# A change to a kernel

A Trainium2 kernel in raw Bass. Each change is traced through the code before it is run; then its result is given, and at the end why.

## The inputs

From the reference program:

~~~python
kernel_name = 'mk_seq_preln_d1_jaxref_r4_0fe826'
_drawn_inputs = setup_inputs
def setup_inputs(seed: int=0):
    np.random.seed(seed)
    _w = jnp.asarray
    def _L0_attn_setup():
        import jax, jax.numpy as jnp
        import numpy as np
        N_HEADS = 16
        key = jax.random.key(seed)
        ks = jax.random.split(key, 6)
        B, C, E = (2, 512, 256)
        s = 1.0 / np.sqrt(E)
        return {'x': jax.random.normal(ks[0], (B, C, E), jnp.float32), 'Wq': jax.random.normal(ks[1], (E, E), jnp.float32) * s, 'Wk': jax.random.normal(ks[2], (E, E), jnp.float32) * s, 'Wv': jax.random.normal(ks[3], (E, E), jnp.float32) * s, 'Wo': jax.random.normal(ks[4], (E, E), jnp.float32) * s, 'bo': jnp.zeros((E,), jnp.float32)}
    _L0_attn_in = _L0_attn_setup()
    def _L0_ffn_setup():
        import jax, jax.numpy as jnp
        import numpy as np
        BLOCK_SIZE = 32
        FP6_E2M3_MAX = 7.5
        def _build_fp6_e2m3_grid():
            vals = set()
            for bits in range(64):
                s = bits >> 5 & 1
                e = bits >> 3 & 3
                m = bits & 7
                v = m / 8.0 if e == 0 else (1.0 + m / 8.0) * 2.0 ** (e - 1)
                vals.add(-v if s else v)
            return np.array(sorted(vals), dtype=np.float32)
        _GRID = jnp.asarray(_build_fp6_e2m3_grid())
        def _nearest_on_grid(x, grid):
            idx = jnp.clip(jnp.searchsorted(grid, x), 0, grid.shape[0] - 1)
            idx_lo = jnp.maximum(idx - 1, 0)
            v_hi = grid[idx]
            v_lo = grid[idx_lo]
            return jnp.where(jnp.abs(x - v_lo) <= jnp.abs(x - v_hi), v_lo, v_hi)
        def _mx_quantize(t, eps=1e-30):
            rows, K = t.shape
            blocks = t.reshape(rows, K // BLOCK_SIZE, BLOCK_SIZE)
            scales = jnp.maximum(jnp.max(jnp.abs(blocks), axis=-1) / FP6_E2M3_MAX, eps)
            q = _nearest_on_grid(blocks / scales[..., None], _GRID)
            return (q, scales)
        key = jax.random.key(seed)
        k1, k2, k3 = jax.random.split(key, 3)
        x = jax.random.normal(k1, (8, 2048, 256), dtype=jnp.float32)
        weight = jax.random.normal(k2, (256, 256), dtype=jnp.float32) * 0.02
        bias = jax.random.normal(k3, (256,), dtype=jnp.float32) * 0.02
        return {'x': x, 'weight': weight, 'bias': bias}
    _L0_ffn_in = _L0_ffn_setup()
    _d = {'L0_attn_x': _L0_attn_in['x'], 'L0_attn_Wq': _L0_attn_in['Wq'], 'L0_attn_Wk': _L0_attn_in['Wk'], 'L0_attn_Wv': _L0_attn_in['Wv'], 'L0_attn_Wo': _L0_attn_in['Wo'], 'L0_attn_bo': _L0_attn_in['bo'], 'L0_ffn_weight': _L0_ffn_in['weight'], 'L0_ffn_bias': _L0_ffn_in['bias']}
    _x0 = _d['L0_attn_x']
    _d['L0_attn_x'] = jax.random.normal(jax.random.fold_in(jax.random.key(seed), 1), (4, 2048, 256), dtype=_x0.dtype)
    del _x0
    return _d
def setup_inputs(seed=0):
    import zlib
    import numpy as np
    out = dict(_drawn_inputs(seed))
    spreads = {'L0_attn_bo': (0.0, 0.1)}
    factors = {'L0_ffn_bias': 2.938}
    for name, (base, spread) in spreads.items():
        noise = np.random.default_rng([zlib.crc32(name.encode()), seed]).standard_normal(out[name].shape)
        drawn = base * np.exp(spread * noise) if base else spread * noise
        out[name] = jnp.asarray(drawn.astype(out[name].dtype))
    for name, factor in factors.items():
        out[name] = (out[name] * factor).astype(out[name].dtype)
    return out
~~~

## The kernel

This version passes the check below. Parts that the changes do not touch are left out, as marked.

~~~python
import concourse.bass as bass
from concourse import mybir
from contextlib import ExitStack
F32 = mybir.dt.float32
BF16 = mybir.dt.bfloat16
I32 = mybir.dt.int32
ALU = mybir.AluOpType
ACT = mybir.ActivationFunctionType
AX = mybir.AxisListType
P = 128
B, C, E = 4, 2048, 256
H, D = 16, 16
HG = 4
NG = B * H // HG
CHUNK = 512
NCH = B * C // CHUNK
TILES = CHUNK // P
QC = C // CHUNK
KB = C // P
EH = E // P
LEVELS = 3
ROWS = 6 * D
VW = D + 1
SCALE = 1.0 / float(E) ** 0.5
EPS = 1e-5
MASKED = -1e38
LOWEST = -3e38
BLOCK = 32
FP6_MAX = 7.5
MIN_SCALE = 1e-30
ROUND = 1.5 * 2.0 ** 20
EXPONENT = 0x7F800000
QC_ORDER = list(range(QC - 1, 1, -1)) + [0, 1]
def key_blocks(qc):
    diagonal, full = [TILES * qc + j for j in range(TILES)], list(range(TILES * qc))
    mixed = []
    for kb in diagonal:
        mixed += [kb] + full[:1]
        full = full[1:]
    return mixed + full
STEPS = [(qc, kb) for qc in QC_ORDER for kb in key_blocks(qc)]
NS = len(STEPS)
STARTS = [s for s in range(NS) if s == 0 or STEPS[s][0] != STEPS[s - 1][0]]
ENDS = [s - 1 for s in STARTS[1:]] + [NS - 1]
DIAGONAL = [s for s, (qc, kb) in enumerate(STEPS) if kb >= TILES * qc]
NPROBS = 4
COPY_LAG = 2
TURN_LAG = 4
PIECES = [(t, c) for c in reversed(range(QC)) for t in range(TILES * c, KB)]
NP = len(PIECES)
KQ_DMAS = 12
MAX_FIRST, MAX_LAST = 0, 36
MAX_ROWS_STEP = 37
RING = 3
def ring_bank(u, n):
    return (n + u) % RING
def heads_before(u, n, heads):
    if u or n >= RING:
        return n - RING + 1
    return max(m - heads + 1 for m in range(heads) if ring_bank(1, m) in [ring_bank(0, k) for k in range(n + 1)])
def step_width(s):
    qc, kb = STEPS[s]
    return CHUNK - max(kb - TILES * qc, 0) * P
def piece_width(n4):
    t, c = PIECES[n4 // HG]
    return CHUNK if c < t // TILES else (t % TILES + 1) * P
def first_of_chunk(n4):
    t, c = PIECES[n4 // HG]
    return n4 % HG == 0 and t == TILES * c
def spread_pieces():
    room = [step_width(s) if MAX_FIRST <= s <= MAX_LAST else 0 for s in range(NS)]
    cost = [piece_width(n4) + 64 for n4 in range(NP * HG)]
    at, done, n4 = [], 0, 0
    for s in range(NS):
        limit = sum(room[:s + 1]) / sum(room) * sum(cost)
        mine = []
        while n4 < NP * HG and done + cost[n4] / 2 <= limit and room[s]:
            mine.append(n4)
            done += cost[n4]
            n4 += 1
        at.append(mine)
    assert n4 == NP * HG
    return at
PIECES_AT = spread_pieces()
def layer_kernel(nc, x, wq, wk, wv, wo, bo, wf, bf, out):
    qk_scratch = nc.dram_tensor("qk_scratch", [2, LEVELS, E, B * C], BF16, kind="Internal").ap()
    v_scratch = nc.dram_tensor("v_scratch", [B, QC, H // HG, P, TILES * HG * VW], F32, kind="Internal").ap()
    ctx_scratch = nc.dram_tensor("ctx_scratch", [B, QC, H // HG, P, TILES * HG * D], F32, kind="Internal").ap()
    x_dram = x.rearrange("b (n j p) e -> (b n) p j e", p=P, j=TILES)
    out_dram = out.rearrange("b (n j p) e -> (b n) p j e", p=P, j=TILES)
    with ExitStack() as stack:
        def sbuf(name, shape, dt=F32):
            return stack.enter_context(nc.sbuf_tensor(name, [P] + shape, dt))
        def sem(name):
            return stack.enter_context(nc.semaphore(name))
        ident = sbuf("ident", [P])
# ... lines 97 to 99 left out
        eps = sbuf("eps", [1])
# ... lines 101 to 103 left out
        w_o = sbuf("w_o", [EH, E])
        w_f = sbuf("w_f", [EH, E])
        w_fT = sbuf("w_fT", [EH, E])
        bias_o = sbuf("bias_o", [E])
        bias_f = sbuf("bias_f", [E])
        ones_row = sbuf("ones_row", [P])
        x_in = [sbuf(f"x_in{u}", [TILES, E]) for u in range(2)]
        stats = sbuf("stats", [TILES, 6])
        moments = sbuf("moments", [TILES, 2])
        deviation = sbuf("deviation", [TILES])
        inv_dev = sbuf("inv_dev", [TILES])
        ARENA = 16 * 1024
        arena = sbuf("arena", [ARENA])
        taken = [0]
        def view(n):
            a = taken[0]
            taken[0] += n
            assert taken[0] <= ARENA
            return arena[:, a:a + n]
# ... lines 123 to 144 left out
        ctx_in = [view(TILES * E).rearrange("p (j e) -> p j e", j=TILES) for u in range(2)]
        ctxT = view(EH * CHUNK).rearrange("p (e n) -> p e n", e=EH)
        xdT = view(EH * CHUNK).rearrange("p (e n) -> p e n", e=EH)
        x_mid = [view(TILES * E).rearrange("p (j e) -> p j e", j=TILES) for u in range(2)]
        xn2 = [view(TILES * E) for u in range(2)]
        hi_round = [view(TILES * E) for u in range(2)]
        even_sum = [view(TILES * E) for u in range(2)]
        lo_round = view(TILES * E)
        odd_sum = view(TILES * E)
        xd = [view(TILES * E).rearrange("p (j e) -> p j e", j=TILES) for u in range(2)]
        y_out = [probs[u][:, 0:TILES * E // CHUNK, :].rearrange("p a (j e) -> p (a j) e", e=E) for u in range(2)]
        NB = TILES * E // BLOCK
# ... lines 157 to 159 left out
        psum = stack.enter_context(nc.psum_tensor("psum", [P, 8, CHUNK], F32))
# ... lines 161 to 163 left out
        turned_ctx, turned_xd, attn_pair, ffn_pair = psum[:, 0:2, :], psum[:, 2:4, :], psum[:, 4:6, :], bank[6:8]
# ... lines 165 to 192 left out
        rows_turned = sem("rows_turned")
        rows_ready = sem("rows_ready")
        scores_ready = sem("scores_ready")
        probs_ready = sem("probs_ready")
        probs_masked = sem("probs_masked")
        values_done = sem("values_done")
        acc_copied = sem("acc_copied")
        acc_turned = sem("acc_turned")
        ctx_ready = sem("ctx_ready")
        den_inverted = sem("den_inverted")
        ctx_stored = [sem(f"ctx_stored{u}") for u in range(2)]
        x_again = [sem(f"x_again{u}") for u in range(2)]
        ctx_loaded = [sem(f"ctx_loaded{u}") for u in range(2)]
        ctx_turned = sem("ctx_turned")
        ctxT_ready = sem("ctxT_ready")
        attn_ready = sem("attn_ready")
        mid_x_ready = sem("mid_x_ready")
        var2_ready = sem("var2_ready")
        dev2_ready = sem("dev2_ready")
        round_ready = sem("round_ready")
        even_ready = sem("even_ready")
        odd_shifted = sem("odd_shifted")
        odd_ready = sem("odd_ready")
        grid_ready = sem("grid_ready")
        xd_ready = sem("xd_ready")
        xd_turned = sem("xd_turned")
        xdT_ready = sem("xdT_ready")
        ffn_ready = sem("ffn_ready")
        y_ready = sem("y_ready")
        y_stored = [sem(f"y_stored{u}") for u in range(2)]
# ... lines 223 to 226 left out
        NW = 7
        started = [(values_done, NPROBS - 1), (acc_copied, 1), (acc_turned, 1), (ctx_ready, 1), (y_ready, 1), (ffn_ready, 1),
                   (xdT_ready, 1)]
        for u in range(2):
            started += [(qk_stored[u], 16), (v_stored[u], 16), (ctx_stored[u], 16), (y_stored[u], 16)]
        unit = {semaphore.name: n for semaphore, n in started}
        def done(eng, semaphore, value):
            eng.wait_ge(semaphore, value + unit[semaphore.name])
        def wait_alone(eng, semaphore, value):
            eng.wait_ge(semaphore, value)
            eng.sem_inc(waits_passed, 1)
        def done_alone(eng, semaphore, value):
            wait_alone(eng, semaphore, value + unit[semaphore.name])
        def chunk_steps(eng, step, deep, peeled=0, between=lambda k: None):
            peeled = max(peeled, (deep - 1) + (deep - 1) % 2)
            for k in range(peeled):
                step(*((k - d, (k - d) // 2, (k - d) % 2) if k >= d else None for d in range(deep)))
                between(k)
            if peeled < NCH:
                with eng.Fori(0, (NCH - peeled) // 2) as i:
                    for k in (peeled, peeled + 1):
                        step(*((i * 2 + k - d, i + (k - d) // 2, (k - d) % 2) for d in range(deep)))
            for k in range(NCH, NCH + deep - 1):
                step(*((k - d, (k - d) // 2, (k - d) % 2) if k - d < NCH else None for d in range(deep)))
        def before_first(g):
            return isinstance(g, int) and g < 0
        def first_use(chunk):
            return isinstance(chunk[1], int) and chunk[1] == 0
        def steps(eng, step, finish):
            for p in range(TURN_LAG):
                step(-1, -1, 1, NS + p, 2)
            with eng.Fori(0, NG // 2 - 1) as i:
                for u in range(2):
                    for p in range(TURN_LAG, NS + TURN_LAG):
                        step(i * 2 + u, i, u, p, 2)
            half = NG // 2 - 1
            for p in range(TURN_LAG, NS + TURN_LAG):
                step(2 * half, half, 0, p, 1)
            for p in range(TURN_LAG, NS):
                step(2 * half + 1, half, 1, p, 0)
            finish(NG - 1)
        def groups(eng, body):
            with eng.Fori(0, NG // 2 - 1) as i:
                body(i * 2, i, 0, False, False)
                body(i * 2 + 1, i, 1, False, False)
            i = NG // 2 - 1
            body(2 * i, i, 0, True, False)
            body(2 * i + 1, i, 1, True, True)
        @block.sync
        def _(sp):
            for semaphore, n in started:
                sp.sem_inc(semaphore, n)
            def load_weights():
                for w_sb, w in ((w_q, wq), (w_k, wk), (w_v, wv), (w_o, wo)):
                    sp.dma_start(w_sb[:, :, :], w.rearrange("(e p) n -> p e n", p=P)).then_inc(weights_loaded, 16)
                sp.dma_start(w_f[:, :, :], wf.rearrange("(e p) n -> p e n", p=P)).then_inc(weights_loaded, 16)
                sp.dma_start(bias_o[0:1, :], bo.rearrange("(a n) -> a n", a=1)).then_inc(weights_loaded, 16)
                sp.dma_start(bias_f[0:1, :], bf.rearrange("(a n) -> a n", a=1)).then_inc(weights_loaded, 16)
            def load_store(new, middle, old):
                if new:
                    n, half, u = new
# ... lines 288 to 305 left out
            K_STACK = ((0, 3, 0, 1), (3, 2, 0, 1), (5, 1, 0, 1))
            Q_STACK = ((0, 3, 0, 0), (3, 2, 1, 0), (5, 1, 2, 0))
            def load_rows(g, half, u, c):
                batch_tokens = (g // QC) * C + c * CHUNK
                head_row = (g % QC) * HG * D
                for which, rows, stack_ in ((0, q_rows, Q_STACK), (1, k_rows, K_STACK)):
                    for first, count, part, step in stack_:
                        for r in range(count):
                            src = qk_scratch[which, part + step * r, bass.ds(head_row, HG * D),
                                             bass.ds(batch_tokens, CHUNK)]
                            sp.dma_start(
                                rows[u][(first + r) * D:(first + r + 1) * D, :, c * CHUNK:(c + 1) * CHUNK],
                                src.rearrange("(h r) n -> r h n", h=HG)).then_inc(kq_loaded[u][c], 16)
            def load_values(g, u):
                sp.dma_start(v_in[u][:, :, :].rearrange("p (c j) d -> p c (j d)", c=QC),
                             v_scratch[bass.ds(g // QC, 1), :, bass.ds(g % QC, 1), :, :]
                             .rearrange("a c g p n -> (a g p) c n")).then_inc(v_loaded[u], 16)
            def load_max_rows(u):
                for l in range(LEVELS):
                    src = max_rows[(l % 2) * 64:(l % 2) * 64 + HG * KB, l // 2, :]
                    sp.dma_start(q_rows[u][ROWS + l:ROWS + l + 1, :, :].rearrange("o h (t n) -> o (h t) n", n=P),
                                 src).then_inc(row_loaded[u], 16)
            def first_group(k):
                c = FIRST_ROWS_STEP + QC - 1 - k
                if 0 <= c < QC:
                    if c == QC - 1:
                        for u in range(2):
                            done_alone(sp, qk_stored[u], 64 * QC // 2)
                            done_alone(sp, v_stored[u], 16 * QC // 2)
                    load_rows(0, 0, 0, c)
                if c == 0:
                    load_values(0, 0)
            FIRST_ROWS_STEP = QC + 2
            chunk_steps(sp, load_store, 3, FIRST_ROWS_STEP + QC, first_group)
            for u in range(2):
                done_alone(sp, qk_stored[u], 64 * NCH // 2)
                done_alone(sp, v_stored[u], 16 * NCH // 2)
            for c in reversed(range(QC)):
                load_rows(1, 0, 1, c)
            load_values(1, 1)
            wait_alone(sp, rows_ready, 1)
            load_max_rows(0)
            def feed(g, half, u, last_pair, last):
                def refill(c, step):
                    if not last_pair:
                        wait_alone(sp, scores_ready, (g * NS + step + 1) * HG)
                        load_rows(g + 2, half + 1, u, c)
                def store_ctx(j):
                    done_alone(sp, ctx_ready, g * QC + j + 1)
                    sp.dma_start(
                        ctx_scratch[bass.ds(g // QC, 1), QC_ORDER[j], bass.ds(g % QC, 1), :, :]
                        .rearrange("a g p n -> (a g p) n"),
                        ctx_out[j % 2][:, :, :, :].rearrange("p j h d -> p (j h d)")).then_inc(ctx_stored[j % 2], 16)
                refill(3, ENDS[0])
                store_ctx(0)
                refill(2, ENDS[1])
                store_ctx(1)
                store_ctx(2)
                if not last:
                    wait_alone(sp, rows_ready, g + 2)
                    wait_alone(sp, scores_ready, g * NS * HG + 1)
                    load_max_rows(1 - u)
                refill(1, ENDS[3])
                refill(0, ENDS[3])
                if not last_pair:
                    done_alone(sp, values_done, g * NS + NS + 1)
                    load_values(g + 2, u)
                store_ctx(3)
            groups(sp, feed)
            for u in range(2):
                done_alone(sp, ctx_stored[u], 16 * NG * QC // 2)
            def load_store_c(new, middle, old, oldest):
                if new:
                    n, half, u = new
                    if not first_use(new):
                        wait_alone(sp, ctx_turned, n - 1)
                    for g in range(H // HG):
                        src = ctx_scratch.rearrange("b c g p n -> (b c) g p n")[bass.ds(n, 1), g, :, :]
                        sp.dma_start(ctx_in[u][:, :, g * HG * D:(g + 1) * HG * D],
                                     src.rearrange("a p (j n) -> (a p) j n", j=TILES)).then_inc(ctx_loaded[u], 16)
                    if not first_use(new):
                        wait_alone(sp, mid_x_ready, n - 1)
                    sp.dma_start(x_in[u][:, :, :], x_dram[bass.ds(n, 1), :, :, :].rearrange("a p j e -> (a p) j e")
                                 ).then_inc(x_again[u], 16)
                if oldest:
                    n, half, u = oldest
                    done_alone(sp, y_ready, n + 1)
                    sp.dma_start(out_dram[bass.ds(n, 1), :, :, :].rearrange("a p j e -> (a p) j e"), y_out[u]
                                 ).then_inc(y_stored[u], 16)
            chunk_steps(sp, load_store_c, 4)
            for u in range(2):
                done_alone(sp, y_stored[u], 16 * NCH // 2)
        @block.gpsimd
        def _(pool):
            nc.gpsimd.memset(ident[:, :], 0.0)
            nc.gpsimd.memset(maskb[:, :], 0.0)
            nc.gpsimd.memset(identb[:, :], 0.0).then_inc(const_step, 1)
            pool.wait_ge(const_step, 1)
            for m in (ident, identb):
                nc.gpsimd.affine_select(out=m[:, :], in_=m[:, :], compare_op=ALU.not_equal, fill=1.0, base=0,
                                        pattern=[[-1, P]], channel_multiplier=1)
            nc.gpsimd.affine_select(out=maskb[:, :], in_=maskb[:, :], compare_op=ALU.is_ge, fill=MASKED, base=0,
                                    pattern=[[-1, P]], channel_multiplier=1).then_inc(consts_ready, 1)
            def low_parts(new, old):
                if old:
                    n, half, u = old
                    for m in range(4):
                        pool.wait_ge(mid_ready, n * 4 + m + 1)
                        nc.gpsimd.tensor_tensor(out=parts[u][m][:, 2, :], in0=rest[m], in1=parts[u][m][:, 1, :],
                                                op=ALU.subtract).then_inc(low_ready, 1)
            chunk_steps(pool, low_parts, 2)
            pool.wait_ge(low_ready, 4 * NCH)
            for u in range(2):
                nc.gpsimd.memset(k_rows[u][ROWS:ROWS + LEVELS, :, :], 1.0).then_inc(one_rows_ready, 1)
                pool.wait_ge(one_rows_ready, u + 1)
            def mask(g, half, u, last_pair, last):
                for d, s in enumerate(DIAGONAL):
                    qc, kb = STEPS[s]
                    j = kb - TILES * qc
                    wait_alone(pool, probs_ready, (g * NS + s) * HG + HG)
                    tri = probs[s % NPROBS][:, :, j * P:(j + 1) * P]
                    nc.gpsimd.affine_select(out=tri, in_=tri, compare_op=ALU.is_ge, fill=0.0, base=0,
                                            pattern=[[0, HG], [1, P]], channel_multiplier=-1
                                            ).then_inc(probs_masked, 1)
            groups(pool, mask)
            done(pool, values_done, NG * NS + 1)
            pool.wait_ge(weights_loaded, 16 * NW)
            def elementwise(new, middle, old):
                if middle:
                    n, half, u = middle
                    pool.wait_ge(round_ready, n + 1)
                    nc.gpsimd.tensor_tensor(out=odd_sum, in0=xn2[u], in1=hi_round[u], op=ALU.add
                                            ).then_inc(odd_shifted, 1)
                    pool.wait_ge(odd_shifted, n + 1)
                    nc.gpsimd.tensor_tensor(out=odd_sum, in0=odd_sum, in1=hi_round[u], op=ALU.subtract
                                            ).then_inc(odd_ready, 1)
                    pool.wait_ge(grid_ready, n + 1)
                    if not first_use(middle):
                        pool.wait_ge(xd_turned, n - 1)
                    nc.gpsimd.tensor_tensor(
                        out=xd[u].rearrange("p j (a b) -> p (j a) b", b=BLOCK),
                        in0=even_sum[u].rearrange("p (a b) -> p a b", b=BLOCK),
                        in1=block_scale[u][:, :, None].broadcast_to([P, NB, BLOCK]), op=ALU.mult
                    ).then_inc(xd_ready, 1)
            chunk_steps(pool, elementwise, 3)
        @block.scalar
        def _(act):
            act.wait_ge(ones_ready, 1)
            def stage_a(new, old):
                def deviations():
                    n, half, u = new
                    act.wait_ge(var_ready, n + 1)
                    nc.scalar.activation(deviation[:, :], moments[:, :, 1], ACT.Sqrt, bias=eps[:, 0:1]
                                         ).then_inc(dev_ready, 1)
                def high(m):
                    n, half, u = old
                    act.wait_ge(proj_ready, n * 4 + m + 1)
                    done(act, qk_stored[u], half * 64)
                    nc.scalar.copy(parts[u][m][:, 0, :], proj_bank[m]).then_inc(high_ready, 1)
                def middle(m):
                    n, half, u = old
                    act.wait_ge(rest_ready, n * 4 + m + 1)
                    nc.scalar.copy(parts[u][m][:, 1, :], rest[m]).then_inc(mid_ready, 1)
                if old:
                    high(0)
# ... lines 471 to 480 left out
                if new:
                    n, half, u = new
                    act.wait_ge(xn_turned, n + 1)
                    nc.scalar.copy(xnT[u], turned_x).then_inc(xnT_ready, 1)
                if old:
                    n, half, u = old
                    for j in range(2):
                        act.wait_ge(v_ready, n * 2 + j + 1)
                        done(act, v_stored[u], half * 16)
                        nc.scalar.copy(
                            v_out[u][:, :, 2 * j:2 * j + 2, :, 0:D],
                            v_bank[j].rearrange("p (j g h d) -> p g j h d", j=2, g=H // HG, h=HG)
                        ).then_inc(v_copied, 1)
            chunk_steps(act, stage_a, 2)
            def copy_acc(cc, steps):
                done(act, values_done, steps + 1)
                done(act, acc_turned, cc)
                nc.scalar.copy(acc_sb[:, :], acc_bank).then_inc(acc_copied, 1)
            def stage_b(g, half, u, p, more):
                group, s, parity = (g, p, u) if p < NS else (g + 1, p - NS, 1 - u)
                a = CHUNK - step_width(s)
                done(act, values_done, group * NS + s - NPROBS + 2)
                for h in range(HG):
                    n = s * HG + h
                    act.wait_ge(scores_ready, group * NS * HG + n + 1)
                    nc.scalar.activation(probs[s % NPROBS][:, h, a:CHUNK], score_bank[ring_bank(parity, n)][:, a:CHUNK],
                                         ACT.Exp, scale=SCALE).then_inc(probs_ready, 1)
                for j, end in enumerate(ENDS):
                    if p == end + COPY_LAG and not before_first(g):
                        copy_acc(g * QC + j, g * NS + end + 1)
            steps(act, stage_b, lambda g: copy_acc(g * QC + QC - 1, g * NS + NS))
            def stage_c(new, middle, old):
                if new:
                    n, half, u = new
                    act.wait_ge(ctx_turned, n + 1)
                    act.wait_ge(attn_ready, n)
                    nc.scalar.copy(ctxT, turned_ctx).then_inc(ctxT_ready, 1)
                if middle:
                    n, half, u = middle
                    act.wait_ge(var2_ready, n + 1)
                    nc.scalar.activation(deviation[:, :], moments[:, :, 1], ACT.Sqrt, bias=eps[:, 0:1]
                                         ).then_inc(dev2_ready, 1)
                if old:
                    n, half, u = old
                    act.wait_ge(xd_turned, n + 1)
                    done(act, ffn_ready, n)
                    nc.scalar.copy(xdT, turned_xd).then_inc(xdT_ready, 1)
            chunk_steps(act, stage_c, 3)
        @block.vector
        def _(dve):
            nc.vector.memset(eps[:, :], EPS)
            for u in range(2):
                nc.vector.memset(v_out[u][:, :, :, :, D:VW], 1.0)
            nc.vector.memset(max_parts[:, :, :, :], LOWEST)
            nc.vector.memset(zerob[:, :], 0.0)
            nc.vector.memset(ones_row[0:1, :], 1.0).then_inc(ones_ready, 1)
            links = [0]
            def link(instruction):
                links[0] += 1
                instruction.then_inc(vchain, 1)
                dve.wait_ge(vchain, links[0])
            def chained(base, per, order):
                count = [0]
                def link_(instruction):
                    count[0] += 1
                    assert count[0] <= per
                    instruction.then_inc(vchain, 1)
                    dve.wait_ge(vchain, base + order * per + count[0])
                return link_
            def quantise(t, lo, hi, amax, scale, inv, blocks, link, link_hi):
                t3 = t.rearrange("p (a b) -> p a b", b=BLOCK)
                link(nc.vector.tensor_reduce(amax, t3, AX.X, ALU.max, apply_absolute_value=True))
                link(nc.vector.tensor_scalar(scale, amax, 1.0 / FP6_MAX, MIN_SCALE, ALU.mult, ALU.max))
                link(nc.vector.reciprocal(inv, scale))
                link(nc.vector.tensor_tensor(out=t3, in0=t3, in1=inv[:, :, None].broadcast_to([P, blocks, BLOCK]),
                                             op=ALU.mult))
                link(nc.vector.tensor_scalar(lo.bitcast(I32), t.bitcast(I32), EXPONENT, None, ALU.bitwise_and))
                link_hi(nc.vector.tensor_scalar(hi, lo, 1.0, ROUND + 0.125, ALU.max, ALU.mult))
                link(nc.vector.tensor_scalar(lo, lo, 1.0, ROUND, ALU.max, ALU.mult))
            PER_A = 2
            base_a = links[0]
            def stage_a(new, old):
                def left(m):
                    n, half, u = old
                    dve.wait_ge(high_ready, n * 4 + m + 1)
                    if not (isinstance(n, int) and n == 0):
                        dve.wait_ge(low_ready, n * 4 + m - 3)
                    nc.vector.tensor_tensor(out=rest[m], in0=proj_bank[m], in1=parts[u][m][:, 0, :],
                                            op=ALU.subtract).then_inc(rest_ready, 1)
# ... lines 570 to 595 left out
            WB = EH * E // BLOCK
# ... lines 597 to 613 left out
            PER_B = 4
            base_b = links_a
            def take_piece(group, u, n4):
                t, c = PIECES[n4 // HG]
                h = n4 % HG
                width = piece_width(n4)
                dve.wait_ge(piece_ready, group * (NP * HG) + n4 + 1)
                return nc.vector.tensor_reduce(max_parts[:, h, t, c:c + 1], max_bank[ring_bank(u, n4)][:, 0:width], AX.X,
                                               ALU.max).then_inc(piece_used, 1)
# ... lines 623 to 634 left out
            def copy_rows(group, loaded):
                dve.wait_ge(rows_turned, group + 1)
                if loaded is not None:
                    dve.wait_ge(*loaded)
                nc.vector.tensor_copy(max_rows[:, 0, :], turn_bank.bitcast(BF16)[:, 0:P])
                nc.vector.tensor_copy(max_rows[0:HG * KB, 1, :],
                                      psum[0:HG * KB, 7, :].bitcast(BF16)[:, P:2 * P]).then_inc(rows_ready, 1)
            for n4 in range(NP * HG):
                take_piece(0, 0, n4)
            split_maxima(0)
            copy_rows(0, None)
            def normalise(g, j):
                turned = turn_bank.rearrange("p (j h d) -> p j h d", j=TILES, h=HG)
                done(dve, acc_turned, g * QC + j + 1)
                nc.vector.reciprocal(inv_den[:, :, :], turned[:, :, :, D]).then_inc(den_inverted, 1)
                dve.wait_ge(den_inverted, g * QC + j + 1)
                done(dve, ctx_stored[j % 2], (g * (QC // 2) + j // 2) * 16)
                nc.vector.tensor_tensor(out=ctx_out[j % 2][:, :, :, :], in0=turned[:, :, :, 0:D],
                                        in1=inv_den[:, :, :, None].broadcast_to([P, TILES, HG, D]),
                                        op=ALU.mult).then_inc(ctx_ready, 1)
            def stage_b(g, half, u, p, more):
                if p < NS and more >= 1:
                    for n4 in PIECES_AT[p]:
                        take_piece(g + 1, 1 - u, n4)
                elif p >= NS and more >= 2:
                    for n4 in PIECES_AT[p - NS]:
                        take_piece(g + 2, u, n4)
                if more >= 1:
                    if p == MAX_LAST:
                        split_maxima(g + 1)
                    if p == MAX_ROWS_STEP:
                        copy_rows(g + 1, (row_loaded[u], half * 48 + 48))
                for j, end in enumerate(ENDS):
                    if p == end + TURN_LAG and not before_first(g):
                        normalise(g, j)
            steps(dve, stage_b, lambda g: normalise(g, QC - 1))
            PER_C = 10
            base_c = base_b + PER_B * NG
            def stage_c(new, middle, old):
                if middle:
                    n, half, u = middle
                    link_ = chained(base_c, PER_C, n)
                    def link_hi(instruction):
                        instruction.then_inc(round_ready, 1)
                        dve.wait_ge(round_ready, n + 1)
                    dve.wait_ge(x_again[u], half * 16 + 16)
                    dve.wait_ge(attn_ready, n + 1)
                    if not first_use(middle):
                        done(dve, y_ready, n - 1)
                    link_(nc.vector.tensor_tensor(out=x_mid[u], in0=attn_pair.rearrange(
                        "p a (j e) -> p (a j) e", e=E), in1=x_in[u][:, :, :], op=ALU.add))
                    for j in range(TILES):
                        ins = nc.vector.bn_stats(stats[:, j, :], x_mid[u][:, j, :])
                    ins.then_inc(mid_x_ready, 1)
                    wait_alone(dve, mid_x_ready, n + 1)
                    for j in range(TILES):
                        ins = nc.vector.bn_aggr(moments[:, j, :], stats[:, j, :])
                    ins.then_inc(var2_ready, 1)
                    dve.wait_ge(dev2_ready, n + 1)
                    link_(nc.vector.reciprocal(inv_dev[:, :], deviation[:, :]))
                    if not first_use(middle):
                        dve.wait_ge(xd_ready, n - 1)
                    for j in range(TILES):
                        ins = nc.vector.tensor_scalar(xn2[u][:, j * E:(j + 1) * E], x_mid[u][:, j, :],
                                                      moments[:, j, 0:1], inv_dev[:, j:j + 1],
                                                      ALU.subtract, ALU.mult)
                    link_(ins)
                    quantise(xn2[u], lo_round, hi_round[u], block_max[:, :], block_scale[u][:, :],
                             inv_scale[:, :], NB, link_, link_hi)
                    link_(nc.vector.tensor_tensor(out=even_sum[u], in0=xn2[u], in1=lo_round, op=ALU.add))
                    nc.vector.tensor_tensor(out=even_sum[u], in0=even_sum[u], in1=lo_round, op=ALU.subtract
                                            ).then_inc(even_ready, 1)
                    dve.wait_ge(even_ready, n + 1)
                    dve.wait_ge(odd_ready, n + 1)
                    nc.vector.tensor_tensor(out=even_sum[u], in0=even_sum[u], in1=odd_sum, op=ALU.min
                                            ).then_inc(grid_ready, 1)
                if old:
                    n, half, u = old
                    done(dve, ffn_ready, n + 1)
                    done(dve, y_stored[u], half * 16)
                    nc.vector.tensor_tensor(
                        out=y_out[u], in0=psum[:, 6:8, :].rearrange("p a (j e) -> p (a j) e", e=E),
                        in1=x_mid[u], op=ALU.add).then_inc(y_ready, 1)
            chunk_steps(dve, stage_c, 3)
        @block.tensor
        def _(pe):
            pe.wait_ge(consts_ready, 1)
            pe.wait_ge(weights_loaded, 16 * NW)
            pe.wait_ge(ones_ready, 1)
            def stage_a(new, old):
                if old:
                    n, half, u = old
                    pe.wait_ge(xnT_ready, n + 1)
                    for m in range(4):
                        if not (isinstance(n, int) and n == 0):
                            pe.wait_ge(rest_ready, n * 4 + m - 3)
                        w = (w_q, w_k)[m // 2]
                        for e in range(EH):
                            ins = nc.tensor.matmul(proj_bank[m], w[:, e, (m % 2) * P:(m % 2 + 1) * P],
                                                   xnT[u][:, e, :], start=(e == 0), stop=(e == EH - 1))
                        ins.then_inc(proj_ready, 1)
                if new:
                    n, half, u = new
                    pe.wait_ge(xn_ready, n + 1)
                    for e in range(EH):
                        for j in range(TILES):
                            ins = nc.tensor.transpose(turned_x[:, e, j * P:(j + 1) * P],
                                                      xn[u][:, j, e * P:(e + 1) * P], ident[:, :])
                    ins.then_inc(xn_turned, 1)
                if old:
                    n, half, u = old
                    for j2 in range(2):
                        if not (isinstance(n, int) and n == 0):
                            pe.wait_ge(v_copied, n * 2 + j2 - 1)
                        for j in range(2):
                            for e in range(EH):
                                t = 2 * j2 + j
                                ins = nc.tensor.matmul(v_bank[j2][:, j * E:(j + 1) * E],
# ... lines 753 to 776 left out
            def turn_maxima(group):
                pe.wait_ge(neg_ready, group + 1)
                flat = neg_max[:, :, :].rearrange("p l n -> p (l n)")
                nc.tensor.transpose(turn_bank.bitcast(BF16)[:, 0:P], flat[:, 0:P], identb[:, :])
                nc.tensor.transpose(psum[0:HG * KB, 7, :].bitcast(BF16)[:, P:2 * P], flat[:, P:P + HG * KB],
                                    identb[:, :]).then_inc(rows_turned, 1)
            def head_scores(g, u, s, h):
                qc, kb = STEPS[s]
                a = CHUNK - step_width(s)
                n = s * HG + h
                if not isinstance(g, int) or g * NS * HG + n >= RING:
                    pe.wait_ge(probs_ready, g * NS * HG + heads_before(u, n, NS * HG))
                nc.tensor.matmul(score_bank[ring_bank(u, n)][:, a:CHUNK],
                                 k_rows[u][0:ROWS + LEVELS, h, kb * P:(kb + 1) * P],
                                 q_rows[u][0:ROWS + LEVELS, h, qc * CHUNK + a:(qc + 1) * CHUNK],
                                 start=True, stop=True).then_inc(scores_ready, 1)
            def values(g, u, s):
                qc, kb = STEPS[s]
                a = max(kb - TILES * qc, 0) * P
                if s in DIAGONAL:
                    pe.wait_ge(probs_masked, g * len(DIAGONAL) + DIAGONAL.index(s) + 1)
                else:
                    pe.wait_ge(probs_ready, (g * NS + s) * HG + HG)
                if s in STARTS:
                    done(pe, acc_copied, g * QC + STARTS.index(s))
                for h in range(HG):
                    ins = nc.tensor.matmul(psum[32 * h:32 * h + VW, 6, a:CHUNK],
                                           v_in[u][:, kb, h * VW:(h + 1) * VW], probs[s % NPROBS][:, h, a:CHUNK],
                                           start=(s in STARTS), stop=(s in ENDS))
                ins.then_inc(values_done, 1)
            def turn_acc(cc):
                done(pe, acc_copied, cc + 1)
                done(pe, ctx_ready, cc)
                for j in range(TILES):
                    ins = nc.tensor.transpose(turn_bank[:, j * P:(j + 1) * P], acc_sb[:, j * P:(j + 1) * P],
                                              ident[:, :])
                ins.then_inc(acc_turned, 1)
# ... lines 814 to 829 left out
            def stage_b(g, half, u, p, more):
                if p + 1 == NS and more:
                    pe.wait_ge(row_loaded[1 - u], (half + u) * 48 + 48)
                pieces, ahead, parity, loads = [], g + 1, 1 - u, half + u + 1
                if p < NS and more >= 1:
                    pieces = PIECES_AT[p]
                elif p >= NS and more >= 2:
                    pieces, ahead, parity, loads = PIECES_AT[p - NS], g + 2, u, half + 2
                for h in range(HG):
# ... lines 839 to 846 left out
                for j, end in enumerate(ENDS):
                    if p == end + TURN_LAG and not before_first(g):
                        pe.wait_ge(rows_ready, g + 2 if p > MAX_ROWS_STEP else g + 1)
                        turn_acc(g * QC + j)
                if p == MAX_ROWS_STEP and more:
                    done(pe, ctx_ready, g * QC + sum(end + TURN_LAG <= p for end in ENDS))
                    turn_maxima(g + 1)
                if p - 1 >= NS:
                    if p - 1 == NS:
                        pe.wait_ge(v_loaded[1 - u], (half + u) * 16 + 16)
                    values(g + 1, 1 - u, p - 1 - NS)
                elif not before_first(g):
                    values(g, u, p - 1)
            def finish(g):
                values(g, g % 2, NS - 1)
                turn_acc(g * QC + QC - 1)
            steps(pe, stage_b, finish)
            done(pe, ctx_ready, NG * QC)
            pe.wait_ge(probs_ready, HG * NG * NS)
            def linear(banks, xT, w, bias):
                for a in range(2):
                    nc.tensor.matmul(banks[a], ones_row[0:1, :], bias[0:1, None, :].broadcast_to([1, 2, E]),
                                     start=True, stop=False)
                    for j in range(2):
                        for e in range(EH):
                            t = 2 * a + j
                            ins = nc.tensor.matmul(banks[a][:, j * E:(j + 1) * E], xT[:, e, t * P:(t + 1) * P],
                                                   w[:, e, :], start=False, stop=(j == 1 and e == EH - 1))
                return ins
            def stage_c(new, middle, old):
                if new:
                    n, half, u = new
                    pe.wait_ge(ctx_loaded[u], half * 64 + 64)
                    for e in range(EH):
                        for j in range(TILES):
                            ins = nc.tensor.transpose(turned_ctx[:, e, j * P:(j + 1) * P],
                                                      ctx_in[u][:, j, e * P:(e + 1) * P], ident[:, :])
                    ins.then_inc(ctx_turned, 1)
                if old:
                    n, half, u = old
                    pe.wait_ge(xd_ready, n + 1)
                    done(pe, xdT_ready, n)
                    for e in range(EH):
                        for j in range(TILES):
                            ins = nc.tensor.transpose(turned_xd[:, e, j * P:(j + 1) * P],
                                                      xd[u][:, j, e * P:(e + 1) * P], ident[:, :])
                    ins.then_inc(xd_turned, 1)
                if new:
                    n, half, u = new
                    pe.wait_ge(ctxT_ready, n + 1)
                    pe.wait_ge(mid_x_ready, n)
                    linear([attn_pair[:, 0, :], attn_pair[:, 1, :]], ctxT, w_o, bias_o
                           ).then_inc(attn_ready, 1)
                if old:
                    n, half, u = old
                    done(pe, xdT_ready, n + 1)
                    done(pe, y_ready, n)
                    linear(ffn_pair, xdT, w_fT, bias_f).then_inc(ffn_ready, 1)
            chunk_steps(pe, stage_c, 3)
_INS = ["L0_attn_x", "L0_attn_Wq", "L0_attn_Wk", "L0_attn_Wv", "L0_attn_Wo", "L0_attn_bo", "L0_ffn_weight",
        "L0_ffn_bias"]
def kernel(**inputs):
    import numpy as np
    import concourse.bacc as bacc
    from concourse import mybir as mb
    from concourse.bass_utils import run_bass_kernel_spmd
    nc = bacc.Bacc("TRN2", target_bir_lowering=False, num_devices=1)
    arrays, args = {}, []
    for name in _INS:
        a = np.ascontiguousarray(inputs[name])
        arrays[f"in_{name}"] = a
        args.append(nc.dram_tensor(f"in_{name}", a.shape, mb.dt.from_np(a.dtype), kind="ExternalInput").ap())
    out = nc.dram_tensor("out", (B, C, E), F32, kind="ExternalOutput").ap()
# ... lines 920 to 923 left out
~~~

## The check

Each version is built for the chip and then run in the instruction-level simulator with its race detector on. The run must end, and the outputs must be finite and agree with the reference within bounds. A version can fail by a data race, a semaphore race, a deadlock, NaN or inf, wrong values, a read of memory that it has not written, or a refusal by the build. The simulator fills memory that was never written with NaN and refuses most reads of bytes that still belong to an earlier tile.

## Change 1, to the kernel above

~~~diff
--- before.py
+++ after.py
@@ -49,8 +49,8 @@
 PIECES = [(t, c) for c in reversed(range(QC)) for t in range(TILES * c, KB)]
 NP = len(PIECES)
 KQ_DMAS = 12
-MAX_FIRST, MAX_LAST = 0, 36
-MAX_ROWS_STEP = 37
+MAX_FIRST, MAX_LAST = 0, 35
+MAX_ROWS_STEP = 36
 RING = 3
 def ring_bank(u, n):
     return (n + u) % RING
@@ -206,6 +206,7 @@
         ctx_turned = sem("ctx_turned")
         ctxT_ready = sem("ctxT_ready")
         attn_ready = sem("attn_ready")
+        attn_used = sem("attn_used")
         mid_x_ready = sem("mid_x_ready")
         var2_ready = sem("var2_ready")
         dev2_ready = sem("dev2_ready")
@@ -345,6 +346,21 @@
             load_values(1, 1)
             wait_alone(sp, rows_ready, 1)
             load_max_rows(0)
+            def load_c(new):
+                n, half, u = new
+                if isinstance(n, int) and n == 2:
+                    for v in range(2):
+                        done_alone(sp, ctx_stored[v], 16 * NG * QC // 2)
+                if not first_use(new):
+                    wait_alone(sp, ctx_turned, n - 1)
+                for g in range(H // HG):
+                    src = ctx_scratch.rearrange("b c g p n -> (b c) g p n")[bass.ds(n, 1), g, :, :]
+                    sp.dma_start(ctx_in[u][:, :, g * HG * D:(g + 1) * HG * D],
+                                 src.rearrange("a p (j n) -> (a p) j n", j=TILES)).then_inc(ctx_loaded[u], 16)
+                if not first_use(new):
+                    wait_alone(sp, mid_x_ready, n - 1)
+                sp.dma_start(x_in[u][:, :, :], x_dram[bass.ds(n, 1), :, :, :].rearrange("a p j e -> (a p) j e")
+                             ).then_inc(x_again[u], 16)
             def feed(g, half, u, last_pair, last):
                 def refill(c, step):
                     if not last_pair:
@@ -370,23 +386,15 @@
                 if not last_pair:
                     done_alone(sp, values_done, g * NS + NS + 1)
                     load_values(g + 2, u)
+                if last:
+                    for v in range(2):
+                        done_alone(sp, ctx_stored[v], 16 * (NG * QC // 2 - 2))
+                        load_c((v, 0, v))
                 store_ctx(3)
             groups(sp, feed)
-            for u in range(2):
-                done_alone(sp, ctx_stored[u], 16 * NG * QC // 2)
             def load_store_c(new, middle, old, oldest):
-                if new:
-                    n, half, u = new
-                    if not first_use(new):
-                        wait_alone(sp, ctx_turned, n - 1)
-                    for g in range(H // HG):
-                        src = ctx_scratch.rearrange("b c g p n -> (b c) g p n")[bass.ds(n, 1), g, :, :]
-                        sp.dma_start(ctx_in[u][:, :, g * HG * D:(g + 1) * HG * D],
-                                     src.rearrange("a p (j n) -> (a p) j n", j=TILES)).then_inc(ctx_loaded[u], 16)
-                    if not first_use(new):
-                        wait_alone(sp, mid_x_ready, n - 1)
-                    sp.dma_start(x_in[u][:, :, :], x_dram[bass.ds(n, 1), :, :, :].rearrange("a p j e -> (a p) j e")
-                                 ).then_inc(x_again[u], 16)
+                if new and not first_use(new):
+                    load_c(new)
                 if oldest:
                     n, half, u = oldest
                     done_alone(sp, y_ready, n + 1)
@@ -510,21 +518,21 @@
                         copy_acc(g * QC + j, g * NS + end + 1)
             steps(act, stage_b, lambda g: copy_acc(g * QC + QC - 1, g * NS + NS))
             def stage_c(new, middle, old):
+                if old:
+                    n, half, u = old
+                    act.wait_ge(xd_turned, n + 1)
+                    done(act, ffn_ready, n)
+                    nc.scalar.copy(xdT, turned_xd).then_inc(xdT_ready, 1)
+                if middle:
+                    n, half, u = middle
+                    act.wait_ge(var2_ready, n + 1)
+                    nc.scalar.activation(deviation[:, :], moments[:, :, 1], ACT.Sqrt, bias=eps[:, 0:1]
+                                         ).then_inc(dev2_ready, 1)
                 if new:
                     n, half, u = new
                     act.wait_ge(ctx_turned, n + 1)
                     act.wait_ge(attn_ready, n)
                     nc.scalar.copy(ctxT, turned_ctx).then_inc(ctxT_ready, 1)
-                if middle:
-                    n, half, u = middle
-                    act.wait_ge(var2_ready, n + 1)
-                    nc.scalar.activation(deviation[:, :], moments[:, :, 1], ACT.Sqrt, bias=eps[:, 0:1]
-                                         ).then_inc(dev2_ready, 1)
-                if old:
-                    n, half, u = old
-                    act.wait_ge(xd_turned, n + 1)
-                    done(act, ffn_ready, n)
-                    nc.scalar.copy(xdT, turned_xd).then_inc(xdT_ready, 1)
             chunk_steps(act, stage_c, 3)
         @block.vector
         def _(dve):
@@ -681,8 +689,9 @@
                     dve.wait_ge(attn_ready, n + 1)
                     if not first_use(middle):
                         done(dve, y_ready, n - 1)
-                    link_(nc.vector.tensor_tensor(out=x_mid[u], in0=attn_pair.rearrange(
-                        "p a (j e) -> p (a j) e", e=E), in1=x_in[u][:, :, :], op=ALU.add))
+                    nc.vector.tensor_tensor(out=x_mid[u], in0=attn_pair.rearrange(
+                        "p a (j e) -> p (a j) e", e=E), in1=x_in[u][:, :, :], op=ALU.add).then_inc(attn_used, 1)
+                    dve.wait_ge(attn_used, n + 1)
                     for j in range(TILES):
                         ins = nc.vector.bn_stats(stats[:, j, :], x_mid[u][:, j, :])
                     ins.then_inc(mid_x_ready, 1)
@@ -704,10 +713,6 @@
                     link_(nc.vector.tensor_tensor(out=even_sum[u], in0=xn2[u], in1=lo_round, op=ALU.add))
                     nc.vector.tensor_tensor(out=even_sum[u], in0=even_sum[u], in1=lo_round, op=ALU.subtract
                                             ).then_inc(even_ready, 1)
-                    dve.wait_ge(even_ready, n + 1)
-                    dve.wait_ge(odd_ready, n + 1)
-                    nc.vector.tensor_tensor(out=even_sum[u], in0=even_sum[u], in1=odd_sum, op=ALU.min
-                                            ).then_inc(grid_ready, 1)
                 if old:
                     n, half, u = old
                     done(dve, ffn_ready, n + 1)
@@ -715,6 +720,12 @@
                     nc.vector.tensor_tensor(
                         out=y_out[u], in0=psum[:, 6:8, :].rearrange("p a (j e) -> p (a j) e", e=E),
                         in1=x_mid[u], op=ALU.add).then_inc(y_ready, 1)
+                if middle:
+                    n, half, u = middle
+                    dve.wait_ge(even_ready, n + 1)
+                    dve.wait_ge(odd_ready, n + 1)
+                    nc.vector.tensor_tensor(out=even_sum[u], in0=even_sum[u], in1=odd_sum, op=ALU.min
+                                            ).then_inc(grid_ready, 1)
             chunk_steps(dve, stage_c, 3)
         @block.tensor
         def _(pe):
@@ -861,8 +872,9 @@
                 values(g, g % 2, NS - 1)
                 turn_acc(g * QC + QC - 1)
             steps(pe, stage_b, finish)
+            pe.wait_ge(probs_ready, HG * NG * NS)
+            pe.wait_ge(rows_ready, NG)
             done(pe, ctx_ready, NG * QC)
-            pe.wait_ge(probs_ready, HG * NG * NS)
             def linear(banks, xT, w, bias):
                 for a in range(2):
                     nc.tensor.matmul(banks[a], ones_row[0:1, :], bias[0:1, None, :].broadcast_to([1, 2, E]),
@@ -874,14 +886,6 @@
                                                    w[:, e, :], start=False, stop=(j == 1 and e == EH - 1))
                 return ins
             def stage_c(new, middle, old):
-                if new:
-                    n, half, u = new
-                    pe.wait_ge(ctx_loaded[u], half * 64 + 64)
-                    for e in range(EH):
-                        for j in range(TILES):
-                            ins = nc.tensor.transpose(turned_ctx[:, e, j * P:(j + 1) * P],
-                                                      ctx_in[u][:, j, e * P:(e + 1) * P], ident[:, :])
-                    ins.then_inc(ctx_turned, 1)
                 if old:
                     n, half, u = old
                     pe.wait_ge(xd_ready, n + 1)
@@ -893,15 +897,23 @@
                     ins.then_inc(xd_turned, 1)
                 if new:
                     n, half, u = new
-                    pe.wait_ge(ctxT_ready, n + 1)
-                    pe.wait_ge(mid_x_ready, n)
-                    linear([attn_pair[:, 0, :], attn_pair[:, 1, :]], ctxT, w_o, bias_o
-                           ).then_inc(attn_ready, 1)
+                    pe.wait_ge(ctx_loaded[u], half * 64 + 64)
+                    for e in range(EH):
+                        for j in range(TILES):
+                            ins = nc.tensor.transpose(turned_ctx[:, e, j * P:(j + 1) * P],
+                                                      ctx_in[u][:, j, e * P:(e + 1) * P], ident[:, :])
+                    ins.then_inc(ctx_turned, 1)
                 if old:
                     n, half, u = old
                     done(pe, xdT_ready, n + 1)
                     done(pe, y_ready, n)
                     linear(ffn_pair, xdT, w_fT, bias_f).then_inc(ffn_ready, 1)
+                if new:
+                    n, half, u = new
+                    pe.wait_ge(ctxT_ready, n + 1)
+                    pe.wait_ge(attn_used, n)
+                    linear([attn_pair[:, 0, :], attn_pair[:, 1, :]], ctxT, w_o, bias_o
+                           ).then_inc(attn_ready, 1)
             chunk_steps(pe, stage_c, 3)
 _INS = ["L0_attn_x", "L0_attn_Wq", "L0_attn_Wk", "L0_attn_Wv", "L0_attn_Wo", "L0_attn_bo", "L0_ffn_weight",
         "L0_ffn_bias"]
~~~

### Trace

1. The diff, in order.
- `MAX_FIRST, MAX_LAST = 0, 35`, `MAX_ROWS_STEP = 36`: max pieces spread over steps 0..35; `split_maxima` at p=35, `turn_maxima` and `copy_rows` at p=36 (bank 7).
- New semaphore `attn_used`.
- `load_c` on sp: writes `ctx_in[u]`, `x_in[u]`; full `ctx_stored` wait at n == 2.
- `feed`, last group: chunks 0 and 1 loaded before `store_ctx(3)`.
- `load_store_c`: loads only for n ≥ 2; the full wait before it is gone.
- ACT `stage_c`: order becomes old, middle, new.
- DVE `stage_c`: the `x_mid` add increments `attn_used` instead of going through `link_`.
- DVE: the `min` that gives `grid_ready` moves behind the old chunk's `y_out`.
- PE: `rows_ready` wait of NG added before phase C and two waits swapped.
- PE `stage_c`: order becomes old transpose, new transpose, old linear, new linear; the new linear waits for `attn_used`, n.

2. Piece schedule. STEPS has 16+12+4+8 = 40 steps; ENDS = 15, 27, 31, 39. At s=35 the step is (qc 1, kb 1), width 512, so room is nonzero, and the limit there is the whole cost. All NP*HG pieces are placed and the assert holds. PE and DVE use the same `PIECES_AT`.

3. Does bank 7 clash at p=36? Turns of acc fall at 19, 31, 35, 43. At p=36 PE waits `done(pe, ctx_ready, g * QC + 3)`, so `normalise(g, 2)` has read bank 7 before `turn_maxima`. DVE at p=35 runs `split_maxima(g+1)` and then `normalise(g, 2)`; PE issues the pieces and the turn of step 35 without needing `copy_rows`. At p=43, `rows_ready` is awaited at g+2 since 43 > 36, so `copy_rows` is over. Closed. Bodies of `split_maxima` and part of PE `stage_b` are left out; nothing is taken from them.

4. Early loads on sp. Is chunk 0 or 1 of `ctx_scratch` complete? They belong to batch 0, groups 0..3. The wait is 16*(32-2) plus the unit of 16, i.e. 30 stores per parity, all of groups 0..14. Could later stores in flight fill the count? The Trainium skill's DMA page warns that two DMAs sharing a semaphore can do that. Here `normalise(15, 1)` waits for 30 stores on parity 1 before `ctx_ready` lets the 31st be issued, and `normalise(15, 2)` waits for 31 on parity 0. The threshold is met by finished stores. Closed.

5. Is the destination free? `x_in` is phase A's, and sp already waited for all `qk_stored` and `v_stored`. `ctx_in` lies in the arena; phase C's views sum to 16*1024 floats, exactly ARENA, so they start at offset 0. What else sits there is in left-out lines (123 to 144); this stays open and is not ruled upon.

6. Later loads. In `chunk_steps(sp, load_store_c, 4)` peeled is 4, so k=2 arrives as int n=2, half=1, and meets the full `ctx_stored` wait of 16*32+16. k=0,1 are skipped as first uses; `ctx_loaded[0]` reaches 64 from the early load, which PE awaits. At n=2 sp needs `ctx_turned` 1 and `mid_x_ready` 1. Closed.

7. PE before phase C: `rows_ready` gets 1 from group 0 and one for each g+1 with g=0..14, total 16 = NG. Reachable. Score banks are covered by `probs_ready`, max banks by `rows_ready`, bank 7 by `ctx_ready`.

8. Cross-engine order in phase C, step k. PE old transpose needs `xd_ready` k-1 from pool step k-1, which needs `grid_ready` k-1 from DVE step k-1, now behind that step's y, which needs `ffn_ready` k-2 from PE step k-1. No dependence on PE step k. ACT middle needs `var2_ready` k from DVE step k, which needs `attn_ready` k from PE step k-1. PE new linear needs `attn_used` k, from DVE step k, and `ctxT_ready` k+1, from ACT after its middle. The order contains no cycle by itself. Bank use: attn banks 4,5 are read only by the add, and `attn_used` guards their rewrite; `ctxT` is guarded by ACT's `attn_ready, n`.

9. The links removed with `link_`. `chained` gives waits at `base + order * per + count[0]`, while each linked instruction increments `vchain` by 1. This arithmetic needs exactly `per` linked instructions in each chunk; the assert only bounds from above. `PER_C = 10` is not in any hunk. Count before: `x_mid` add 1; reciprocal 2; `xn2` 3; in `quantise` amax 4, scale 5, inv 6, t3 multiply 7, mask 8, then `hi` goes to `link_hi`, final `lo` 9; `even_sum` add 10. This agrees with PER_C. After: the add is out, leaving 9.

10. Run by hand. Chunk n=0: `vchain` starts at base_c; the nine links wait for base_c+1 to base_c+9, each reached; value ends at base_c+9. Chunk n=1: the add increments `attn_used` to 2 and passes; `bn_stats`, `bn_aggr` pass; ACT gives `dev2_ready` 2. Then `link_(nc.vector.reciprocal(inv_dev...))` increments `vchain` to base_c+10 and waits for base_c + 10 + 1 = base_c+11.
Could anything else raise it? All printed increments of `vchain` are on DVE, made by `link` and `link_`; DVE itself is parked in the wait, so no later DVE instruction can issue one, and the phase bases fit the original counts. `attn_used` does not count here. The wait can never be met.

11. Consequences: DVE stops in step k=2, before chunk 0's y. Pool waits for `round_ready` 2, PE waits for `y_ready` or `attn_used` further on, and sp for `y_ready` 1. `dve` is in the peeled part (peeled = 2) for k=0,1; chunk n=1 is middle at the first Fori trip, where n is an expression but has the same value.

12. Weighing. The stall at chunk 1 comes on every schedule. The open arena question in step 5 concerns an earlier moment but has no line in support of a fault, and the other reorderings close. The forecast is a hang: DVE waits for base_c+11 with `vchain` at base_c+10, since one link was removed and `PER_C` was kept at 10.

Verdict before the run: it deadlocks (chance of passing: 2 in 100).

### Result

The version deadlocked.

~~~text
DeadlockException: Deadlock detected!
simulate(): machine quiescent with 7 timeline(s) still parked — deadlock:
  Core 0: DVE waits for an instruction of its own.
  The program has branches, so an instruction said to be still to come may never run.
  Core 0: DVE is stuck at I-6736 (EventSemaphore, just before kernel.py:707): vchain (Sem104) is 118 and must be >= 119. DVE I-6730 (Reciprocal, kernel.py:703) adds 1 on each pass of its loop, and DVE is stuck in that loop at I-6736; 26 more instructions would add to it.
  Core 0: PE is stuck at I-12686 (EventSemaphore, just before kernel.py:895): xd_ready (Sem168) is 1 and must be >= 2. PL I-1690 (TensorTensor, kernel.py:453) would add 1, but comes 3 instructions after I-1685, where PL is stuck; 2 more instructions would add to it.
  Core 0: PL is stuck at I-1685 (TensorTensor, kernel.py:445): round_ready (Sem163) is 1 and must be >= 2. DVE I-6764 (TensorScalarPtr, kernel.py:566) would add 1, but comes 16 instructions after I-6736, where DVE is stuck; 2 more instructions would add to it.
  Core 0: SP is stuck at I-1089 (EventSemaphore, just before kernel.py:401): y_ready (Sem172) is 1 and must be >= 2. DVE I-6777 (TensorTensor, kernel.py:720) would add 1, but comes 23 instructions after I-6736, where DVE is stuck; 3 more instructions would add to it.
  Core 0: ACT is stuck at I-4268 (EventSemaphore, just before kernel.py:525): xd_turned (Sem169) is 1 and must be >= 2. PE I-12641 (Matmult, kernel.py:895) adds 1 on each pass of its loop, and PE is stuck in that loop at I-12686; 3 more instructions would add to it.
~~~

## Trying a fix

Steps 9 and 10 already found it. The message's `vchain` 118 is base_c+10 after the `inv_dev` Reciprocal, and the 119 is base_c+11, so base_c is 108. Nine linked instructions remain per chunk, so `PER_C` must be 9; the add keeps its `attn_used` wait.

~~~diff
--- before.py
+++ after.py
@@ -677,5 +677,5 @@
                         normalise(g, j)
             steps(dve, stage_b, lambda g: normalise(g, QC - 1))
-            PER_C = 10
+            PER_C = 9
             base_c = base_b + PER_B * NG
             def stage_c(new, middle, old):
~~~

With nine links and a stride of 9, chunk n waits for base_c+9n+1 to base_c+9n+9, exactly what DVE has added, and the assert still holds. No later phase uses the base. The failed run already issued the early loads without a reported race. The remaining risk is the reordered steady state and tail, never reached so far; traced through `grid_ready`, `attn_used`, `xdT_ready` and `y_ready`, they show no cycle or unguarded rewrite. Chance of passing: 92 in 100.

The patched version passed the check.

The pass confirms a stride of 9 in the simulator; the patched version was not run on a chip. The patch cures the fault, adds no order and gives up no part of the change. The hunks of change 1 ran only together. The forecast's "never reached so far" is too wide: PE had finished step k=2 and was parked in k=3. `chained` itself could be mended with an exact check of the count per chunk.

## Why change 1 failed

The deciding rule is the code's own arithmetic: `link_` adds 1 per call but waits for `base + order * per + count[0]`, so each chunk must make exactly `per` calls. Before the change, ten calls met `PER_C = 10`; the assert bounds only from above. A chip would be harmed too (not run): the Trainium skill's page on debugging hangs names unsatisfiable semaphore waits as a cause of kernel hangs.

The trace in hindsight. The forecast of a hang was right, and steps 9 and 10 decided it.

Step 11 is false on PE, "PE waits for `y_ready` or `attn_used` further on". In step k=2 PE needs raw `y_ready` 1, set by `started`, and `attn_used` 2, already given. It goes on to k=3 and parks at `xd_ready` 2, as printed.

Step 5 left the arena's earlier tenants open because of left-out lines. The patched version leaves the early loads untouched and passes, which settles that doubt for this check only.

To carry over. When an instruction is moved off a counted chain helper onto its own semaphore, recount the links per iteration and compare them with the stride constant. An upper-bound assert does not catch a missing link, and the first iteration still passes.
